# A change to a kernel

A Trainium2 kernel in raw Bass. Each change is traced through the code before it is run; then its result is given, and at the end why.

## The inputs

From the reference program:

~~~python
kernel_name = 'mk_prb_d1_jaxref_r8_8f213f'
~~~

The reference program's inputs, by name, type and shape:

~~~text
L0_attn_x: float32 [4, 1024, 128]
L0_attn_W_attn: float32 [384, 128]
L0_attn_W_proj: float32 [128, 128]
L0_attn_lora_attn_A: float32 [128, 64]
L0_attn_lora_attn_B: float32 [64, 384]
L0_attn_lora_proj_A: float32 [128, 64]
L0_attn_lora_proj_B: float32 [64, 128]
L0_attn_bn_gamma: float32 [384]
L0_attn_bn_beta: float32 [384]
L0_ffn_W_fc: float32 [512, 128]
L0_ffn_ln_w: float32 [512]
L0_ffn_ln_b: float32 [512]
L0_ffn_W_proj: float32 [128, 512]
~~~

## The kernel

This version passes the check below. Parts that the changes do not touch are left out, as marked.

~~~python
from contextlib import ExitStack
import concourse.bass as bass
from concourse import mybir
F32, F16, BF16 = mybir.dt.float32, mybir.dt.float16, mybir.dt.bfloat16
ALU = mybir.AluOpType
ACT = mybir.ActivationFunctionType
AXX = mybir.AxisListType.X
REDUCE_ABSMAX = bass.bass_isa.ReduceOp.absmax
P = 128
BATCH, T, C, R, H = 4, 1024, 128, 64, 512
TOKENS = BATCH * T
NT = TOKENS // P
GT = 4
NG = NT // GT
QT = T // P
HC = H // P
LN_EPS, BN_EPS, Q_EPS = 1e-5, 1e-5, 1e-6
XS = 16.0
# ... lines 19 to 21 left out
SLOTS = 2
MASKED = -float(2 ** 36)
ORDER = [0, 2, 4, 6, 7, 5, 3, 1]
# ... lines 25 to 30 stand in the diff
def block_kernel(nc, x_d, w_d, lora_d, out_d):
    x_v = x_d.rearrange("b (n p) c -> p (b n) c", p=P)
    out_v = out_d.rearrange("b (n p) c -> p (b n) c", p=P)
    with ExitStack() as ctx:
        def sb(name, shape, dt=F32):
            return ctx.enter_context(nc.sbuf_tensor(name, shape, dt))
        def sem(name):
            return ctx.enter_context(nc.semaphore(name))
        x_sb = sb("x_sb", [P, NT, C])
        w_sb = sb("w_sb", [P, W_COLS + N_COLS])
        lora_sb = sb("lora_sb", [R, L_END])
        ident = sb("ident", [P, P])
        ident_bf = sb("ident_bf", [P, P], BF16)
        mask_bf = sb("mask_bf", [P, P], BF16)
# ... lines 45 to 51 stand in the diff
        ln_tmp = sb("ln_tmp", [P, 3, NT])
        ln_nmean = sb("ln_nmean", [P, NT])
# ... lines 54 to 59 stand in the diff
        below = sb("below", [P, H], F16)
        wq_fc = sb("wq_fc", [P, H], F16)
        wq_pf = sb("wq_pf", [P, HC, C], F16)
        wq_pf32 = sb("wq_pf32", [P, HC, C])
        lnb_bc = sb("lnb_bc", [P, HC, P])
        lnw_abs = sb("lnw_abs", [P, 2])
        lnw_s = sb("lnw_s", [P, HC])
        ffn_scale = sb("ffn_scale", [P, 2])
        wm = sb("wm", [P, 3, C])
        wmT = sb("wmT", [P, 3 * C])
        woT = sb("woT", [P, C])
        two_proj = sb("two_proj", [P, C])
        gram = sb("gram", [P, C + 1])
# ... lines 73 to 77 left out
        amax = sb("amax", [P, 10])
        m_f = sb("m_f", [P, C + 1])
        u_f = sb("u_f", [P, C])
# ... lines 81 to 84 left out
        bias4 = sb("bias4", [P, GT, C])
        g_ring = sb("g_ring", [P, 2, GT, H])
# ... lines 87 to 91 left out
        z_hi = sb("z_hi", [P, 2, HC, GT * P], F16)
        z_lo = sb("z_lo", [P, 2, HC, GT * P], F16)
# ... lines 94 to 103 left out
        rowsum_s = sb("rowsum_s", [P, 4])
        rinv = sb("rinv", [P, 4])
        banks = ctx.enter_context(nc.psum_tensor("banks", [P, 8, 512], F32))
# ... lines 107 to 118 stand in the diff
        xn_act, xn_pool, xT_done, xhi_done, xlo_done, gram_done = (
# ... lines 120 to 125 stand in the diff
        zT_done, zhi_done, zlo_done, f_done, fout_done, fadd_done = (
            sem("zT_done"), sem("zhi_done"), sem("zlo_done"), sem("f_done"), sem("fout_done"), sem("fadd_done"))
        gram_cp, bn_z, bn_arg, bn_pow, bn_w, m_mm = (
            sem("gram_cp"), sem("bn_z"), sem("bn_arg"), sem("bn_pow"), sem("bn_w"), sem("m_mm"))
        m_abs, m_all, m_split, bias_done = sem("m_abs"), sem("m_all"), sem("m_split"), sem("bias_done")
        q_mm, qhi_done, qlo_done = sem("q_mm"), sem("qhi_done"), sem("qlo_done")
        u_mm, uhi_done, ulo_done, badd_done = sem("u_mm"), sem("uhi_done"), sem("ulo_done"), sem("badd_done")
# ... lines 133 to 138 left out
        def wait(eng, semaphore, value):
            if not isinstance(value, int) or value > 0:
                eng.wait_ge(semaphore, value)
        class Sequence:
            def __init__(self, eng, semaphore):
                self.eng, self.semaphore, self.count = eng, semaphore, 0
# ... lines 145 to 152 stand in the diff
        def tokens(n, k=1):
# ... lines 154 to 163 stand in the diff
                    sp.wait_ge(fin_done, QT * b + k + 1 + SLOTS)
                    sp.dma_start(out_v[:, row, :], x_sb[:, row, :]).then_inc(out_done, 16)
            sp.wait_ge(out_done, 16 * NT)
# ... lines 167 to 210 stand in the diff
                    pool.wait_ge(farg_done, 2 * g + half + 1)
                    seq.link(nc.gpsimd.tensor_tensor(f_r[:, u, 0, two], f_arg[:, u, 0, two], neg_half[:, 0:2], ALU.pow))
                    nc.gpsimd.tensor_tensor(f_r[:, u, 1, two], f_r[:, u, 0, two], f_arg[:, u, 1, two],
                                            ALU.mult).then_inc(fr_done, 1)
                    pool.wait_ge(fr_done, 2 * g + half + 1)
                    for t in range(2 * half, 2 if half == 0 else 3):
                        nc.gpsimd.tensor_scalar(g_ring[:, u, t, :], g_ring[:, u, t, :], f_r[:, u, 0, t:t + 1],
                                                f_r[:, u, 1, t:t + 1], ALU.mult, ALU.add).then_inc(z_pool, 1)
            def f_add(g):
                pool.wait_ge(fout_done, g + 1)
                rows = x_sb[:, GT * g:GT * (g + 1), :].rearrange("p t c -> p (t c)")
                nc.gpsimd.tensor_tensor(rows, rows, f_out[:, g % 2, :], ALU.add).then_inc(fadd_done, 1)
# ... lines 223 to 239 stand in the diff
            def exp_bias(b, k):
                n, par = QT * b + k, k % 2
                pool.wait_ge(max_done, n + 1)
                nc.gpsimd.tensor_tensor(nbias[:, par:par + 1], nmax[:, par:par + 1], amax[:, 8:9],
                                        ALU.mult).then_inc(nb_done, 1)
            def scale_sum(b, k):
                n, slot = QT * b + k, k % 4
# ... lines 247 to 258 left out
            with pool.Fori(0, BATCH - 1) as b:
                attend(b, False)
            attend(BATCH - 1, True)
# ... lines 262 to 311 stand in the diff
                nc.scalar.activation(g_ring[:, u, 3, :], g_ring[:, u, 3, :], ACT.Identity, bias=f_r[:, u, 1, 3:4],
# ... lines 313 to 342 stand in the diff
            with act.Fori(0, NG // 2) as p:
                for u in range(2):
                    g = 2 * p + u
                    act.wait_ge(q_mm, g + 1)
                    nc.scalar.activation(qT_hi[:, tokens(GT * g, GT)], banks[:, 5 + 2 * u, :], ACT.Identity,
                                         bias=amax[:, 9:10]).then_inc(qhi_done, 1)
                    act.wait_ge(u_mm, g + 1)
                    nc.scalar.activation(u_hi[:, bass.ds(GT * g, GT), :], banks[:, 6 - 6 * u, :], ACT.Copy).then_inc(uhi_done, 1)
            def exps(b, k):
                n, par, slot, width = QT * b + k, k % 2, k % 4, P * (ORDER[k] + 1)
# ... lines 353 to 384 left out
        def _(dve):
            seq = Sequence(dve, dve_seq)
            dve.sem_inc(qlo_done, SLOTS)
# ... lines 388 to 460 stand in the diff
            def f_stats(g, u):
                def stats(t):
                    dve.wait_ge(gelu_done, GT * g + t + 1)
                    seq.mark(nc.vector.bn_stats(fst[:, u, t, :], g_ring[:, u, t, :]))
                def aggregate(half):
                    for t in (2 * half, 2 * half + 1):
                        seq.mark(nc.vector.bn_aggr(f_mv[:, u, t, :], fst[:, u, t, :]))
                def arguments(half):
                    two = slice(2 * half, 2 * half + 2)
                    nc.vector.tensor_scalar(f_arg[:, u, 1, two], f_mv[:, u, two, 0], -1.0, None, ALU.mult)\
                        .then_inc(fneg_done, 1)
                    nc.vector.tensor_scalar(f_arg[:, u, 0, two], f_mv[:, u, two, 1], LN_EPS, None, ALU.add)\
                        .then_inc(farg_done, 1)
# ... lines 474 to 480 stand in the diff
                arguments(0)
                aggregate(1)
                seq.settle()
                arguments(1)
            F_STATS = 2 * GT
            def z_low(g, u):
# ... lines 487 to 497 stand in the diff
            seq.link(nc.vector.tensor_scalar(bn[:, 1, :], zb[:, :, C], 1.0 / (XS * TOKENS), None, ALU.mult))
            seq.link(nc.vector.tensor_tensor(bn[:, 2, :], bn[:, 1, :], bn[:, 1, :], ALU.mult))
            seq.link(nc.vector.scalar_tensor_tensor(bn[:, 3, :], bn[:, 0, :], 1.0 / (XS * XS * TOKENS), bn[:, 2, :],
# ... lines 501 to 506 stand in the diff
            seq.link(nc.vector.tensor_tensor(bn[:, 8, :], beta_c, bn[:, 7, :], ALU.subtract))
            seq.mark(nc.vector.tensor_tensor(bn[:, 9, 0:1], bn[:, 6, 0:1], bn[:, 6, 1:2], ALU.mult))
            nc.vector.tensor_tensor(bn[:, 10, 0:1], bn[:, 8, 0:1], bn[:, 6, 1:2], ALU.mult).then_inc(bn_w, 1)
            nc.vector.tensor_scalar(wv_scaled[:], wm[:, 2, :], bn[:, 6, 2:3], None, ALU.mult).then_inc(bn_w, 1)
# ... lines 511 to 527 stand in the diff
            seq.settle()
            seq.mark(nc.vector.reciprocal(amax[:, 6:8], amax[:, 4:6]))
            seq.mark(nc.vector.tensor_scalar(amax[:, 8:9], amax[:, 4:5], float(C) ** -0.5 / (XS * XS), None, ALU.mult))
# ... lines 531 to 535 left out
            seq.mark(nc.vector.tensor_copy(u_hi_w[:], u_f[:]))
            seq.mark(nc.vector.tensor_scalar(amax[:, 9:10], m_f[:, C:C + 1], XS, None, ALU.mult))
            seq.settle()
# ... lines 539 to 554 stand in the diff
                    g = 2 * p + u
                    dve.wait_ge(qhi_done, g + 1)
                    nc.vector.scalar_tensor_tensor(qT_lo[:, tokens(GT * g, GT)], banks[:, 5 + 2 * u, :], amax[:, 9:10],
                                                   qT_hi[:, tokens(GT * g, GT)], ALU.add, ALU.subtract).then_inc(qlo_done, 1)
# ... lines 559 to 562 left out
            def row_max(b, k):
                n, par = QT * b + k, k % 2
                dve.wait_ge(s_done, n + 1)
                nc.vector.tensor_reduce(
                    nmax[:, par:par + 1],
                    banks[:, 2 * par:2 * par + 2, :].rearrange("p a n -> p (a n)")[:, 0:P * (ORDER[k] + 1)],
                    axis=AXX, op=ALU.max, negate=True).then_inc(max_done, 1)
            def e_low(b, k):
                n, par = QT * b + k, k % 2
                dve.wait_ge(pv_done, n - 1 + SLOTS)
                for c in range(CHUNKS[k]):
                    j0, j1 = GT * c, min(GT * (c + 1), ORDER[k] + 1)
                    dve.wait_ge(ehi_done, BATCH_CHUNKS * b + CHUNK0[k] + c + 1)
                    nc.vector.scalar_tensor_tensor(eT_lo[:, par, j0:j1, :].rearrange("p j t -> p (j t)"),
                                                   banks[:, 5 + (CHUNK0[k] + c) % 2, 0:P * (j1 - j0)], ES,
                                                   eT_hi[:, par, j0:j1, :].rearrange("p j t -> p (j t)"),
                                                   ALU.mult, ALU.subtract).then_inc(elo_done, 1)
            def row_inverse(b, k):
                n, slot = QT * b + k, k % 4
                dve.wait_ge(sum_done, n + 1)
                seq.mark(nc.vector.reciprocal(rinv[:, slot:slot + 1], rowsum_s[:, slot:slot + 1]))
            def finish(b, k):
# ... lines 585 to 591 stand in the diff
            row_max(0, 0)
            row_max(0, 1)
            e_low(0, 0)
# ... lines 595 to 611 left out
            attend(BATCH - 1, True)
        @block.tensor
        def _(pe):
# ... lines 615 to 702 stand in the diff
            mm(banks[:, 7, 257:257 + C], bv_bc[:], two_proj[:], start=True, stop=False)
# ... lines 704 to 718 stand in the diff
                for u in range(2):
                    g = 2 * p + u
                    xs = tokens(GT * g, GT)
                    q_bank = banks[:, 5 + 2 * u, :]
                    pe.wait_ge(qlo_done, g - 1 + SLOTS)
                    pe.wait_ge(ulo_done, g - 1 + SLOTS)
# ... lines 725 to 727 left out
                    for t in range(GT):
                        n, to = GT * g + t, banks[:, 6 - 6 * u, tokens(t)]
                        mm(to, xT_hi[:, tokens(n)], u_hi_w[:], start=True, stop=False)
                        mm(to, xT_hi[:, tokens(n)], u_lo_w[:], start=False, stop=False)
                        last = mm(to, xT_lo[:, tokens(n)], u_hi_w[:], start=False, stop=True)
# ... lines 733 to 749 left out
            def transpose_probs(b, k):
                n, par = QT * b + k, k % 2
                pe.wait_ge(exp_done, n + 1 + SLOTS)
                for c in range(CHUNKS[k]):
                    chunk = CHUNK0[k] + c
                    pe.wait_ge(elo_done, BATCH_CHUNKS * b + chunk - 1 + SLOTS)
                    for j in range(GT * c, min(GT * (c + 1), ORDER[k] + 1)):
                        last = nc.tensor.transpose(banks[:, 5 + chunk % 2, tokens(j - GT * c)], e_ring[:, par, tokens(j)],
                                                   ident[:])
                    last.then_inc(eT_done, 1)
            def attend_values(b, k):
                n, par, blocks = QT * b + k, k % 2, ORDER[k] + 1
                pe.wait_ge(elo_done, BATCH_CHUNKS * b + CHUNK0[k] + CHUNKS[k] + SLOTS)
                pe.wait_ge(fin_done, n - 1 + SLOTS)
                to = banks[:, 4 + 3 * par, 0:C]
                for j in range(blocks):
                    vh = u_hi[:, bass.ds(QT * b + j, 1), :].rearrange("p o c -> p (o c)")
                    vl = u_lo[:, bass.ds(QT * b + j, 1), :].rearrange("p o c -> p (o c)")
                    mm(to, eT_hi[:, par, j, :], vh, start=(j == 0), stop=False)
# ... lines 769 to 774 stand in the diff
            def attend(b, last):
                for k in range(QT):
# ... lines 777 to 811 left out
~~~

## The check

Each version is built for the chip and then run in the instruction-level simulator with its race detector on. The run must end, and the outputs must be finite and agree with the reference within bounds. A version can fail by a data race, a semaphore race, a deadlock, NaN or inf, wrong values, a read of memory that it has not written, or a refusal by the build. The simulator fills memory that was never written with NaN and refuses most reads of bytes that still belong to an earlier tile.

## Change 1, to the kernel above

~~~diff
--- before.py
+++ after.py
@@ -25,6 +25,11 @@
 CHUNKS = [1 if i < GT else 2 for i in ORDER]
 CHUNK0 = [sum(CHUNKS[:k]) for k in range(QT)]
 BATCH_CHUNKS = sum(CHUNKS)
+LN_BLOCKS = [(0, 4), (4, 8), (8, 16), (16, 24), (24, 32)]
+LN_BLOCK_OF = [next(i for i, (a, b) in enumerate(LN_BLOCKS) if a <= GT * g < b) for g in range(NG)]
+XN_SLOTS = 4
+XT_BANKS = [5, 6]
+ZT_BANKS = [2, 3, 5, 6]
 W_FC, W_PF, W_QKV, W_QKVT, W_O, W_OT, W_COLS = 0, 512, 1024, 1408, 1792, 1920, 2048
 N_COLS = 2 * HC + 6
 L_AT, L_B, L_PAT, L_PB, L_END = 0, 128, 512, 640, 768
@@ -45,7 +50,7 @@
         ones = sb("ones", [P, P])
         az = sb("az", [R, 3, 3 * C])
         neg_half = sb("neg_half", [P, 2 * GT])
-        xn_ring = sb("xn_ring", [P, 2, GT, C + 1])
+        xn_ring = sb("xn_ring", [P, XN_SLOTS, GT, C + 1])
         xT_hi = sb("xT_hi", [P, TOKENS], F16)
         xT_lo = sb("xT_lo", [P, TOKENS], F16)
         ln_st = sb("ln_st", [P, NT, 6])
@@ -54,6 +59,8 @@
         ln_arg = sb("ln_arg", [P, NT])
         ln_r = sb("ln_r", [P, NT])
         ln_nb = sb("ln_nb", [P, NT])
+        table_in = sb("table_in", [P, 1])
+        table_out = sb("table_out", [P, 2])
         wabs = sb("wabs", [P, 2])
         thr = sb("thr", [P, 4])
         abs_junk = sb("abs_junk", [P, H])
@@ -107,12 +114,12 @@
         cols = w_sb[:, W_COLS:W_COLS + N_COLS]
         lnw_c, lnb_c = cols[:, 0:HC], cols[:, HC:2 * HC]
         gamma_c, beta_c = cols[:, 2 * HC:2 * HC + 3], cols[:, 2 * HC + 3:2 * HC + 6]
-        x_in = [sem(f"x_in{k}") for k in range(4)]
+        x_in = [sem(f"x_in{k}") for k in range(len(LN_BLOCKS))]
         wfc_in, w_in, lora_in = sem("wfc_in"), sem("w_in"), sem("lora_in")
         consts = sem("consts")
         dve_seq = sem("dve_seq")
         pool_seq = sem("pool_seq")
-        wabs_done, thr_sum = sem("wabs_done"), sem("thr_sum")
+        wabs_done, thr_sum, table_ready = sem("wabs_done"), sem("thr_sum"), sem("table_ready")
         wq_fc_done, wq_pf_done = sem("wq_fc_done"), sem("wq_pf_done")
         ln_stats_done, ln_nmean_done, fneg_done = sem("ln_stats_done"), sem("ln_nmean_done"), sem("fneg_done")
         ln_arg_done, ln_nb_done = sem("ln_arg_done"), sem("ln_nb_done")
@@ -120,6 +127,7 @@
             sem("xn_act"), sem("xn_pool"), sem("xT_done"), sem("xhi_done"), sem("xlo_done"), sem("gram_done"))
         prep_mm, prep_wm, woT_done, two_mm, two_done = (
             sem("prep_mm"), sem("prep_wm"), sem("woT_done"), sem("two_mm"), sem("two_done"))
+        pf32_done, lnb_done = sem("pf32_done"), sem("lnb_done")
         lnw_red, lnw_all, lnw_done = sem("lnw_red"), sem("lnw_all"), sem("lnw_done")
         h_done, gelu_done, farg_done = sem("h_done"), sem("gelu_done"), sem("farg_done")
         fr_done, z_pool, z_act = sem("fr_done"), sem("z_pool"), sem("z_act")
@@ -145,8 +153,8 @@
             def mark(self, instruction):
                 instruction.then_inc(self.semaphore, 1)
                 self.count = self.count + 1
-            def settle(self):
-                self.eng.wait_ge(self.semaphore, self.count)
+            def settle(self, running=0):
+                self.eng.wait_ge(self.semaphore, self.count - running)
             def link(self, instruction):
                 self.mark(instruction)
                 self.settle()
@@ -154,10 +162,11 @@
             return bass.ds(n * P, k * P)
         @block.sync
         def _(sp):
-            for k in range(4):
-                if k == 1:
+            for k, (first, end) in enumerate(LN_BLOCKS):
+                if k == 3:
                     sp.dma_start(w_sb[:, W_FC:W_PF], w_d[:, W_FC:W_PF]).then_inc(wfc_in, 16)
-                sp.dma_start(x_sb[:, 8 * k:8 * k + 8, :], x_v[:, 8 * k:8 * k + 8, :]).then_inc(x_in[k], 16)
+                sp.dma_start(x_sb[:, first:end, :], x_v[:, first:end, :]).then_inc(x_in[k], 16)
+            sp.dma_start(w_sb[:, W_PF:], w_d[:, W_PF:]).then_inc(w_in, 16)
             with sp.Fori(0, BATCH) as b:
                 for k in range(QT):
                     row = bass.ds(QT * b + ORDER[k], 1)
@@ -167,44 +176,49 @@
         @block.gpsimd
         def _(pool):
             seq = Sequence(pool, pool_seq)
-            nc.gpsimd.memset(ones[:], 1.0).then_inc(consts, 1)
+            pool.sem_inc(fadd_done, SLOTS)
+            nc.gpsimd.memset(table_in[:], 0.0).then_inc(table_ready, 1)
             seq.mark(nc.gpsimd.memset(neg_half[:], -0.5))
             seq.mark(nc.gpsimd.memset(ident[:], 0.0))
-            seq.mark(nc.gpsimd.memset(ident_bf[:], 0.0))
-            seq.mark(nc.gpsimd.memset(mask_bf[:], 0.0))
-            seq.mark(nc.gpsimd.memset(az[:], 0.0))
             seq.settle()
             nc.gpsimd.affine_select(out=ident[:], in_=ident[:], compare_op=ALU.not_equal, fill=1.0,
                                     base=0, pattern=[[-1, P]], channel_multiplier=1).then_inc(consts, 1)
             nc.gpsimd.memset(xn_ring[:, :, :, C:C + 1], 1.0).then_inc(consts, 1)
+            nc.gpsimd.memset(ones[:], 1.0).then_inc(consts, 1)
+            seq.mark(nc.gpsimd.memset(ident_bf[:], 0.0))
+            seq.mark(nc.gpsimd.memset(mask_bf[:], 0.0))
+            def ln_norm(k):
+                first, end = LN_BLOCKS[k]
+                block_tiles = slice(first, end)
+                pool.wait_ge(ln_arg_done, k + 1)
+                seq.link(nc.gpsimd.tensor_tensor(ln_r[:, block_tiles], ln_arg[:, block_tiles], neg_half[:, 0:end - first], ALU.pow))
+                nc.gpsimd.tensor_tensor(ln_nb[:, block_tiles], ln_nmean[:, block_tiles], ln_r[:, block_tiles],
+                                        ALU.mult).then_inc(ln_nb_done, 1)
+                pool.wait_ge(ln_nb_done, k + 1)
+                for g in range(first // GT, end // GT):
+                    wait(pool, gram_done, g + 1 - XN_SLOTS)
+                    n = GT * g + GT - 1
+                    nc.gpsimd.tensor_scalar(xn_ring[:, g % XN_SLOTS, GT - 1, 0:C], x_sb[:, n, :], ln_r[:, n:n + 1],
+                                            ln_nb[:, n:n + 1], ALU.mult, ALU.add).then_inc(xn_pool, 1)
+            ln_norm(0)
+            ln_norm(1)
+            seq.mark(nc.gpsimd.memset(az[:], 0.0))
+            ln_norm(2)
+            seq.settle()
+            pool.wait_ge(lora_in, 16)
+            for m in range(3):
+                spread = az[:, m, :].rearrange("r (i three) -> r i three", three=3)[:, :, m]
+                nc.gpsimd.tensor_copy(spread, lora_sb[:, L_AT:L_AT + C]).then_inc(consts, 1)
+            ln_norm(3)
+            pool.wait_ge(lnw_red, 1)
+            nc.gpsimd.partition_all_reduce(lnw_abs[:, 1:2], lnw_abs[:, 0:1], P, REDUCE_ABSMAX).then_inc(lnw_all, 1)
+            ln_norm(4)
             nc.gpsimd.affine_select(out=ident_bf[:], in_=ident_bf[:], compare_op=ALU.not_equal, fill=1.0,
                                     base=0, pattern=[[-1, P]], channel_multiplier=1).then_inc(consts, 1)
             nc.gpsimd.affine_select(out=mask_bf[:], in_=mask_bf[:], compare_op=ALU.is_ge, fill=MASKED,
                                     base=0, pattern=[[-1, P]], channel_multiplier=1).then_inc(consts, 1)
-            pool.wait_ge(lora_in, 16)
-            for m in range(3):
-                spread = az[:, m, :].rearrange("r (i three) -> r i three", three=3)[:, :, m]
-                nc.gpsimd.tensor_copy(spread, lora_sb[:, L_AT:L_AT + C]).then_inc(consts, 1)
-            def ln_norm(p):
-                eight = slice(8 * p, 8 * p + 8)
-                pool.wait_ge(ln_arg_done, p + 1)
-                seq.link(nc.gpsimd.tensor_tensor(ln_r[:, eight], ln_arg[:, eight], neg_half[:], ALU.pow))
-                nc.gpsimd.tensor_tensor(ln_nb[:, eight], ln_nmean[:, eight], ln_r[:, eight],
-                                        ALU.mult).then_inc(ln_nb_done, 1)
-                pool.wait_ge(ln_nb_done, p + 1)
-                for u in range(2):
-                    g = 2 * p + u
-                    wait(pool, gram_done, g - 1)
-                    for t in range(2, GT):
-                        n = GT * g + t
-                        nc.gpsimd.tensor_scalar(xn_ring[:, u, t, 0:C], x_sb[:, n, :], ln_r[:, n:n + 1],
-                                                ln_nb[:, n:n + 1], ALU.mult, ALU.add).then_inc(xn_pool, 1)
-            ln_norm(0)
-            ln_norm(1)
-            ln_norm(2)
-            pool.wait_ge(lnw_red, 1)
-            nc.gpsimd.partition_all_reduce(lnw_abs[:, 1:2], lnw_abs[:, 0:1], P, REDUCE_ABSMAX).then_inc(lnw_all, 1)
-            ln_norm(3)
+            pool.wait_ge(w_in, 16)
+            nc.gpsimd.tensor_copy(lnb_bc[:], lnb_c.unsqueeze(2).broadcast_to([P, HC, P])).then_inc(lnb_done, 1)
             def normalise(g, u):
                 for half in range(2):
                     two = slice(2 * half, 2 * half + 2)
@@ -223,17 +237,19 @@
             for g in range(NG):
                 normalise(g, g % 2)
                 if g == 0:
+                    pool.wait_ge(wq_pf_done, 1)
+                    nc.gpsimd.tensor_copy(wq_pf32[:], wq_pf[:]).then_inc(pf32_done, 1)
                     pool.wait_ge(bn_arg, 1)
                     nc.gpsimd.tensor_tensor(bn[:, 5, :], bn[:, 4, :], neg_half[:, 0:3], ALU.pow).then_inc(bn_pow, 1)
-                if g == 2:
-                    pool.wait_ge(m_abs, 1)
+                if g == 3:
+                    pool.wait_ge(m_abs, 2)
                     nc.gpsimd.partition_all_reduce(amax[:, 2:4], amax[:, 0:2], P, REDUCE_ABSMAX).then_inc(m_all, 1)
-                if g >= 2:
-                    f_add(g - 2)
-            f_add(NG - 2)
-            f_add(NG - 1)
+                if g >= 3:
+                    f_add(g - 3)
+            for g in range(NG - 3, NG):
+                f_add(g)
             with pool.Fori(0, NG) as g:
-                pool.wait_ge(fadd_done, g + 1)
+                pool.wait_ge(fadd_done, g + 1 + SLOTS)
                 pool.wait_ge(bias_done, GT)
                 nc.gpsimd.tensor_tensor(x_sb[:, bass.ds(GT * g, GT), :], x_sb[:, bass.ds(GT * g, GT), :], bias4[:],
                                         ALU.add).then_inc(badd_done, 1)
@@ -262,50 +278,64 @@
         @block.scalar
         def _(act):
             act.dma_start(lora_sb[:], lora_d[:, :]).then_inc(lora_in, 16)
-            act.dma_start(w_sb[:, W_PF:], w_d[:, W_PF:]).then_inc(w_in, 16)
             act.sem_inc(exp_done, SLOTS)
-            act.wait_ge(wfc_in, 16)
-            nc.scalar.activation(abs_junk[:], w_sb[:, W_FC:W_FC + H], ACT.Abs, accum_out=wabs[:, 0:1]).then_inc(wabs_done, 1)
-            act.wait_ge(w_in, 16)
-            act.wait_ge(wabs_done, 1)
-            nc.scalar.activation(abs_junk[:], w_sb[:, W_PF:W_PF + H], ACT.Abs, accum_out=wabs[:, 1:2]).then_inc(wabs_done, 1)
-            def ln_norm(g, u):
-                act.wait_ge(ln_nb_done, g // 2 + 1)
-                wait(act, gram_done, g - 1)
-                for t in range(2):
+            act.wait_ge(table_ready, 1)
+            nc.scalar.activation(table_out[:, 0:1], table_in[:], ACT.Gelu).then_inc(table_ready, 1)
+            def weight_sum(k, col, arrived):
+                act.wait_ge(arrived, 16)
+                wait(act, wabs_done, k)
+                nc.scalar.activation(abs_junk[:], w_sb[:, col:col + H], ACT.Abs, accum_out=wabs[:, k:k + 1]).then_inc(wabs_done, 1)
+            def ln_norm(g):
+                act.wait_ge(ln_nb_done, LN_BLOCK_OF[g] + 1)
+                wait(act, gram_done, g + 1 - XN_SLOTS)
+                for t in range(GT - 1):
                     n = GT * g + t
-                    nc.scalar.activation(xn_ring[:, u, t, 0:C], x_sb[:, n, :], ACT.Identity,
+                    nc.scalar.activation(xn_ring[:, g % XN_SLOTS, t, 0:C], x_sb[:, n, :], ACT.Identity,
                                          bias=ln_nb[:, n:n + 1], scale=ln_r[:, n:n + 1]).then_inc(xn_act, 1)
-            def x_hi(g, u):
+            def x_hi(g):
                 act.wait_ge(xT_done, g + 1)
-                nc.scalar.activation(xT_hi[:, tokens(GT * g, GT)], banks[:, 5 + u, :], ACT.Copy).then_inc(xhi_done, 1)
-            ln_norm(0, 0)
-            for g in range(1, NG):
-                ln_norm(g, g % 2)
-                x_hi(g - 1, (g - 1) % 2)
-                if g == 4:
-                    act.wait_ge(prep_mm, 3)
-                    nc.scalar.activation(wmT[:], banks[:, 0, 0:3 * C], ACT.Copy).then_inc(prep_wm, 1)
-                    nc.scalar.activation(wm[:].rearrange("p j c -> p (j c)"), banks[:, 1, 0:3 * C], ACT.Copy).then_inc(prep_wm, 1)
-                    nc.scalar.activation(woT[:], banks[:, 2, 0:C], ACT.Copy).then_inc(woT_done, 1)
-            x_hi(NG - 1, 1)
+                nc.scalar.activation(xT_hi[:, tokens(GT * g, GT)], banks[:, XT_BANKS[g % 2], :], ACT.Copy).then_inc(xhi_done, 1)
+            def gelu(g, u, t):
+                act.wait_ge(h_done, GT * g + t + 1)
+                if t == 0:
+                    wait(act, zT_done, HC * (g - 1))
+                nc.scalar.activation(g_ring[:, u, t, :], banks[:, t % 2, :], ACT.Gelu, scale=1.0 / XS).then_inc(gelu_done, 1)
+            ln_norm(0)
+            ln_norm(1)
+            x_hi(0)
+            ln_norm(2)
+            x_hi(1)
+            weight_sum(0, W_FC, wfc_in)
+            ln_norm(3)
+            x_hi(2)
+            ln_norm(4)
+            x_hi(3)
+            weight_sum(1, W_PF, w_in)
+            ln_norm(5)
+            x_hi(4)
+            act.wait_ge(prep_mm, 2)
+            nc.scalar.activation(wmT[:], banks[:, 2, 0:3 * C], ACT.Copy).then_inc(prep_wm, 1)
+            nc.scalar.activation(woT[:], banks[:, 3, 0:C], ACT.Copy).then_inc(woT_done, 1)
+            ln_norm(6)
+            x_hi(5)
+            ln_norm(7)
+            gelu(0, 0, 0)
+            x_hi(6)
+            gelu(0, 0, 1)
+            x_hi(7)
+            gelu(0, 0, 2)
+            gelu(0, 0, 3)
+            act.wait_ge(prep_mm, 3)
+            nc.scalar.activation(wm[:].rearrange("p j c -> p (j c)"), banks[:, 4, 0:3 * C], ACT.Copy).then_inc(prep_wm, 1)
             act.wait_ge(two_mm, 1)
-            nc.scalar.activation(two_proj[:], banks[:, 4, 0:C], ACT.Copy).then_inc(two_done, 1)
-            def gelus(g, u):
-                for t in range(GT):
-                    n = GT * g + t
-                    act.wait_ge(h_done, n + 1)
-                    if t == 0:
-                        wait(act, zT_done, HC * (g - 1))
-                    nc.scalar.activation(g_ring[:, u, t, :], banks[:, t % 2, :], ACT.Gelu,
-                                         scale=1.0 / XS).then_inc(gelu_done, 1)
+            nc.scalar.activation(two_proj[:], banks[:, 3, 0:C], ACT.Copy).then_inc(two_done, 1)
             def z_high(g, u):
                 for c in range(HC):
                     act.wait_ge(zT_done, HC * g + c + 1)
                     if c == 0:
                         wait(act, f_done, g - 1)
                         act.wait_ge(lnw_done, 1)
-                    nc.scalar.activation(z_hi[:, u, c, :], banks[:, 2 + c % 2, :], ACT.Copy,
+                    nc.scalar.activation(z_hi[:, u, c, :], banks[:, ZT_BANKS[c], :], ACT.Copy,
                                          scale=lnw_s[:, c:c + 1]).then_inc(zhi_done, 1)
             def z_norm(g, u):
                 act.wait_ge(fr_done, 2 * g + 2)
@@ -313,30 +343,30 @@
                                      scale=f_r[:, u, 0, 3:4]).then_inc(z_act, 1)
             def f_scaled(g, u):
                 act.wait_ge(f_done, g + 1)
-                wait(act, fadd_done, g - 1)
+                act.wait_ge(fadd_done, g - 1 + SLOTS)
                 nc.scalar.activation(f_out[:, u, :], banks[:, 4, :], ACT.Copy, scale=ffn_scale[:, 0:1]).then_inc(fout_done, 1)
-            gelus(0, 0)
+            def ffn_step(g, u):
+                gelu(g, u, 0)
+                gelu(g, u, 1)
+                if not isinstance(g, int) or g >= 3:
+                    f_scaled(g - 3, 1 - u)
+                gelu(g, u, 2)
+                gelu(g, u, 3)
+                z_high(g - 1, 1 - u)
+                z_norm(g, u)
             z_norm(0, 0)
-            gelus(1, 1)
-            z_high(0, 0)
-            z_norm(1, 1)
-            gelus(2, 0)
-            z_high(1, 1)
-            z_norm(2, 0)
+            ffn_step(1, 1)
+            ffn_step(2, 0)
             act.wait_ge(m_mm, 1)
             for t in range(GT):
                 nc.scalar.activation(bias4[:, t, :], banks[:, 7, 257:257 + C], ACT.Copy).then_inc(bias_done, 1)
-            f_scaled(0, 0)
-            def ffn_step(g, u):
-                gelus(g, u)
-                z_high(g - 1, 1 - u)
-                z_norm(g, u)
-                f_scaled(g - 2, u)
             with act.Fori(1, 3) as p:
                 ffn_step(2 * p + 1, 1)
                 ffn_step(2 * p + 2, 0)
             ffn_step(7, 1)
+            f_scaled(5, 1)
             z_high(7, 1)
+            nc.scalar.activation(table_out[:, 1:2], table_in[:], ACT.Exp).then_inc(table_ready, 1)
             f_scaled(6, 0)
             f_scaled(7, 1)
             act.wait_ge(m_split, 1)
@@ -388,73 +418,67 @@
             dve.sem_inc(ulo_done, SLOTS)
             dve.sem_inc(fin_done, SLOTS)
             dve.sem_inc(elo_done, SLOTS)
-            def ln_stats(p, step):
-                for n in (8 * p + 2 * step, 8 * p + 2 * step + 1):
-                    nc.vector.bn_stats(ln_st[:, n, :], x_sb[:, n, :]).then_inc(ln_stats_done, 1)
-            def ln_moments(p, step):
-                eight = slice(8 * p, 8 * p + 8)
-                diff, total, mean2 = ln_tmp[:, 0, eight], ln_tmp[:, 1, eight], ln_tmp[:, 2, eight]
+            def ln_stats(n):
+                nc.vector.bn_stats(ln_st[:, n, :], x_sb[:, n, :]).then_inc(ln_stats_done, 1)
+            def ln_moments(k, step):
+                first, end = LN_BLOCKS[k]
+                at = slice(first, end)
+                diff, total, mean2 = ln_tmp[:, 0, at], ln_tmp[:, 1, at], ln_tmp[:, 2, at]
                 if step == 0:
-                    dve.wait_ge(ln_stats_done, 8 * (p + 1))
-                    seq.mark(nc.vector.tensor_tensor(diff, ln_st[:, eight, 1], ln_st[:, eight, 4], ALU.subtract))
-                    seq.mark(nc.vector.tensor_tensor(total, ln_st[:, eight, 2], ln_st[:, eight, 5], ALU.add))
-                    seq.mark(nc.vector.tensor_tensor(mean2, ln_st[:, eight, 1], ln_st[:, eight, 4], ALU.add))
+                    dve.wait_ge(ln_stats_done, end)
+                    seq.mark(nc.vector.tensor_tensor(diff, ln_st[:, at, 1], ln_st[:, at, 4], ALU.subtract))
+                    seq.mark(nc.vector.tensor_tensor(total, ln_st[:, at, 2], ln_st[:, at, 5], ALU.add))
+                    seq.mark(nc.vector.tensor_tensor(mean2, ln_st[:, at, 1], ln_st[:, at, 4], ALU.add))
                 if step == 1:
                     seq.settle()
                     seq.mark(nc.vector.tensor_tensor(diff, diff, diff, ALU.mult))
-                    nc.vector.tensor_scalar(ln_nmean[:, eight], mean2, -0.5, None, ALU.mult).then_inc(ln_nmean_done, 1)
+                    nc.vector.tensor_scalar(ln_nmean[:, at], mean2, -0.5, None, ALU.mult).then_inc(ln_nmean_done, 1)
                 if step == 2:
                     seq.settle()
                     seq.mark(nc.vector.scalar_tensor_tensor(total, diff, C / 4.0, total, ALU.mult, ALU.add))
                 if step == 3:
                     seq.settle()
-                    nc.vector.tensor_scalar(ln_arg[:, eight], total, 1.0 / (C * XS * XS), LN_EPS / (XS * XS),
+                    nc.vector.tensor_scalar(ln_arg[:, at], total, 1.0 / (C * XS * XS), LN_EPS / (XS * XS),
                                             ALU.mult, ALU.add).then_inc(ln_arg_done, 1)
             def x_low(g):
                 dve.wait_ge(xhi_done, g + 1)
-                nc.vector.tensor_tensor(xT_lo[:, tokens(GT * g, GT)], banks[:, 5 + g % 2, :],
+                nc.vector.tensor_tensor(xT_lo[:, tokens(GT * g, GT)], banks[:, XT_BANKS[g % 2], :],
                                         xT_hi[:, tokens(GT * g, GT)], ALU.subtract).then_inc(xlo_done, 1)
             def threshold(k):
                 dve.wait_ge(thr_sum, k + 1)
-                seq.link(nc.vector.tensor_scalar(thr[:, 2 * k:2 * k + 1], banks[:, 4 - k, 0:1], 0.5 / (H * C), 0.5 * Q_EPS,
+                seq.link(nc.vector.tensor_scalar(thr[:, 2 * k:2 * k + 1], banks[:, 4 - 2 * k, 0:1], 0.5 / (H * C), 0.5 * Q_EPS,
                                                  ALU.mult, ALU.add))
                 seq.link(nc.vector.tensor_scalar(thr[:, 2 * k + 1:2 * k + 2], thr[:, 2 * k:2 * k + 1], -1.0, None, ALU.mult))
             def quantise(k, src, dst):
                 seq.link(nc.vector.tensor_scalar(below[:], src, thr[:, 2 * k + 1:2 * k + 2], None, ALU.is_lt))
                 return nc.vector.scalar_tensor_tensor(dst, src, thr[:, 2 * k:2 * k + 1], below[:], ALU.is_gt, ALU.subtract)
-            for p in range(4):
-                dve.wait_ge(x_in[p], 16)
+            for k, (first, end) in enumerate(LN_BLOCKS):
+                dve.wait_ge(x_in[k], 16)
+                for n in range(first, end):
+                    ln_stats(n)
                 for step in range(4):
-                    ln_stats(p, step)
-                    if p > 1:
-                        ln_moments(p - 1, step)
-                if p == 0:
-                    for step in range(4):
-                        ln_moments(0, step)
-                if p == 1:
+                    ln_moments(k, step)
+                if k == 2:
+                    x_low(0)
+                    x_low(1)
                     threshold(0)
                     quantise(0, w_sb[:, W_FC:W_FC + H], wq_fc[:]).then_inc(wq_fc_done, 1)
+                if k == 3:
+                    x_low(2)
                     dve.wait_ge(w_in, 16)
                     nc.vector.tensor_reduce(lnw_abs[:, 0:1], lnw_c, axis=AXX, op=ALU.max,
                                             apply_absolute_value=True).then_inc(lnw_red, 1)
-                if p >= 2:
-                    x_low(2 * p - 4)
-                    x_low(2 * p - 3)
-            for step in range(4):
-                ln_moments(3, step)
+            x_low(3)
+            x_low(4)
             threshold(1)
-            seq.mark(quantise(1, w_sb[:, W_PF:W_PF + H], wq_pf32[:].rearrange("p k c -> p (k c)")))
-            x_low(4)
-            seq.settle()
-            nc.vector.tensor_copy(wq_pf[:], wq_pf32[:]).then_inc(wq_pf_done, 1)
+            quantise(1, w_sb[:, W_PF:W_PF + H], wq_pf[:].rearrange("p k c -> p (k c)")).then_inc(wq_pf_done, 1)
+            x_low(5)
             dve.wait_ge(lnw_all, 1)
             seq.link(nc.vector.tensor_scalar(ffn_scale[:, 0:1], lnw_abs[:, 1:2], 1.0 / ZS, 1e-30, ALU.mult, ALU.max))
             seq.mark(nc.vector.reciprocal(ffn_scale[:, 1:2], ffn_scale[:, 0:1]))
-            x_low(5)
+            x_low(6)
             seq.settle()
             nc.vector.tensor_scalar(lnw_s[:], lnw_c, ffn_scale[:, 1:2], None, ALU.mult).then_inc(lnw_done, 1)
-            seq.mark(nc.vector.tensor_copy(lnb_bc[:], lnb_c.unsqueeze(2).broadcast_to([P, HC, P])))
-            x_low(6)
             x_low(7)
             dve.wait_ge(gram_done, NG)
             nc.vector.tensor_copy(gram[:], banks[:, 7, 0:C + 1]).then_inc(gram_cp, 1)
@@ -474,7 +498,7 @@
                 stats(0)
                 stats(1)
                 stats(2)
-                seq.settle()
+                seq.settle(1)
                 stats(3)
                 aggregate(0)
                 seq.settle()
@@ -487,11 +511,11 @@
                 wait(dve, f_done, g - 1)
                 for c in range(HC):
                     dve.wait_ge(zhi_done, HC * g + c + 1)
-                    nc.vector.scalar_tensor_tensor(z_lo[:, u, c, :], banks[:, 2 + c % 2, :], lnw_s[:, c:c + 1],
+                    nc.vector.scalar_tensor_tensor(z_lo[:, u, c, :], banks[:, ZT_BANKS[c], :], lnw_s[:, c:c + 1],
                                                    z_hi[:, u, c, :], ALU.mult, ALU.subtract).then_inc(zlo_done, 1)
             f_stats(0, 0)
             dve.wait_ge(bn_z, 1)
-            zb = banks[:, 5, 0:3 * (C + 1)].rearrange("p (j c) -> p j c", j=3)
+            zb = banks[:, 7, 0:3 * (C + 1)].rearrange("p (j c) -> p j c", j=3)
             for j in range(3):
                 seq.link(nc.vector.tensor_tensor_reduce(out=bn_prod[:], in0=zb[:, j, 0:C], in1=wm[:, j, :], scale=1.0, scalar=0.0,
                                                         op0=ALU.mult, op1=ALU.add, accum_out=bn[:, 0, j:j + 1]))
@@ -501,6 +525,7 @@
                                                     ALU.mult, ALU.subtract))
             nc.vector.tensor_scalar(bn[:, 4, :], bn[:, 3, :], 0.0, BN_EPS, ALU.max, ALU.add).then_inc(bn_arg, 1)
             f_stats(1, 1)
+            z_low(0, 0)
             dve.wait_ge(bn_pow, 1)
             seq.link(nc.vector.tensor_tensor(bn[:, 6, :], gamma_c, bn[:, 5, :], ALU.mult))
             seq.link(nc.vector.tensor_tensor(bn[:, 7, :], bn[:, 1, :], bn[:, 6, :], ALU.mult))
@@ -511,17 +536,24 @@
             nc.vector.tensor_copy(bv_bc[:], bn[:, 8, 2:3].broadcast_to([P, P])).then_inc(bn_w, 1)
             seq.settle()
             nc.vector.tensor_scalar(wq_scaled[:], wm[:, 0, :], bn[:, 9, 0:1], None, ALU.mult).then_inc(bn_w, 1)
-            z_low(0, 0)
+            f_stats(2, 0)
+            z_low(1, 1)
             dve.wait_ge(m_mm, 1)
             seq.mark(nc.vector.tensor_copy(m_f[:], banks[:, 7, 0:C + 1]))
             seq.mark(nc.vector.tensor_copy(u_f[:], banks[:, 7, C + 1:2 * C + 1]))
             seq.settle()
-            seq.mark(nc.vector.tensor_reduce(amax[:, 0:1], m_f[:], axis=AXX, op=ALU.max, apply_absolute_value=True))
-            seq.mark(nc.vector.tensor_reduce(amax[:, 1:2], u_f[:], axis=AXX, op=ALU.max, apply_absolute_value=True))
-            seq.settle()
-            nc.vector.tensor_copy(amax[:, 0:2], amax[:, 0:2]).then_inc(m_abs, 1)
-            f_stats(2, 0)
-            z_low(1, 1)
+            nc.vector.tensor_reduce(amax[:, 0:1], m_f[:], axis=AXX, op=ALU.max, apply_absolute_value=True).then_inc(m_abs, 1)
+            nc.vector.tensor_reduce(amax[:, 1:2], u_f[:], axis=AXX, op=ALU.max, apply_absolute_value=True).then_inc(m_abs, 1)
+            start = seq.count
+            with dve.Fori(1, 3) as p:
+                seq.count = start + 2 * F_STATS * (p - 1)
+                f_stats(2 * p + 1, 1)
+                z_low(2 * p, 0)
+                f_stats(2 * p + 2, 0)
+                z_low(2 * p + 1, 1)
+            seq.count = start + 4 * F_STATS
+            f_stats(7, 1)
+            z_low(6, 0)
             dve.wait_ge(m_all, 1)
             seq.mark(nc.vector.tensor_scalar(amax[:, 4:5], amax[:, 2:3], 1.0, 1.0 / MS, ALU.max, ALU.mult))
             seq.mark(nc.vector.tensor_scalar(amax[:, 5:6], amax[:, 3:4], 1e-30, 1.0 / MS, ALU.max, ALU.mult))
@@ -539,16 +571,6 @@
             seq.mark(nc.vector.tensor_scalar(amax[:, 7:8], amax[:, 7:8], XS * ES, None, ALU.mult))
             seq.link(nc.vector.tensor_tensor(m_lo[:], m_f[:, 0:C], m_hi[:], ALU.subtract))
             nc.vector.tensor_tensor(u_lo_w[:], u_f[:], u_hi_w[:], ALU.subtract).then_inc(m_split, 1)
-            start = seq.count
-            with dve.Fori(1, 3) as p:
-                seq.count = start + 2 * F_STATS * (p - 1)
-                f_stats(2 * p + 1, 1)
-                z_low(2 * p, 0)
-                f_stats(2 * p + 2, 0)
-                z_low(2 * p + 1, 1)
-            seq.count = start + 4 * F_STATS
-            f_stats(7, 1)
-            z_low(6, 0)
             z_low(7, 1)
             with dve.Fori(0, NG // 2) as p:
                 for u in range(2):
@@ -585,7 +607,7 @@
                 n, slot = QT * b + k, k % 4
                 seq.settle()
                 dve.wait_ge(pv_done, n + 1 + SLOTS)
-                dve.wait_ge(badd_done, NG)
+                dve.wait_ge(badd_done, 2 * (b + 1))
                 row = x_sb[:, bass.ds(QT * b + ORDER[k], 1), :].rearrange("p o c -> p (o c)")
                 nc.vector.scalar_tensor_tensor(row, banks[:, 4 + 3 * (k % 2), 0:C], rinv[:, slot:slot + 1], row,
                                                ALU.mult, ALU.add).then_inc(fin_done, 1)
@@ -615,88 +637,92 @@
             mm = nc.tensor.matmul
             pe.sem_inc(eT_done, SLOTS)
             pe.sem_inc(pv_done, SLOTS)
-            pe.wait_ge(consts, 1)
-            pe.wait_ge(wabs_done, 1)
-            mm(banks[:, 4, 0:1], ones[:], wabs[:, 0:1], start=True, stop=True).then_inc(thr_sum, 1)
-            def ln_products(g, u, first):
-                pe.wait_ge(xn_act, 2 * (g + 1))
-                pe.wait_ge(xn_pool, 2 * (g + 1))
+            def ln_products(g):
+                slot = g % XN_SLOTS
+                pe.wait_ge(xn_act, (GT - 1) * (g + 1))
+                pe.wait_ge(xn_pool, g + 1)
                 wait(pe, xlo_done, g - 1)
                 for t in range(GT):
-                    last = nc.tensor.transpose(banks[:, 5 + u, tokens(t)], xn_ring[:, u, t, 0:C], ident[:])
+                    last = nc.tensor.transpose(banks[:, XT_BANKS[g % 2], tokens(t)], xn_ring[:, slot, t, 0:C], ident[:])
                 last.then_inc(xT_done, 1)
                 for t in range(GT):
-                    last = mm(banks[:, 7, 0:C + 1], xn_ring[:, u, t, 0:C], xn_ring[:, u, t, :], start=(first and t == 0),
-                              stop=(isinstance(g, int) and g == NG - 1 and t == GT - 1))
+                    last = mm(banks[:, 7, 0:C + 1], xn_ring[:, slot, t, 0:C], xn_ring[:, slot, t, :],
+                              start=(g == 0 and t == 0), stop=(g == NG - 1 and t == GT - 1))
                 last.then_inc(gram_done, 1)
-            pe.wait_ge(w_in, 16)
-            pe.wait_ge(consts, 8)
-            pe.wait_ge(lora_in, 16)
-            for m in range(3):
-                mm(banks[:, 0, 0:3 * C], lora_sb[:, L_B + C * m:L_B + C * (m + 1)], az[:, m, :], start=(m == 0), stop=False)
-            mm(banks[:, 0, 0:3 * C], ident[:], w_sb[:, W_QKVT:W_QKVT + 3 * C], start=False, stop=True).then_inc(prep_mm, 1)
-            for j in range(3):
-                to = banks[:, 1, C * j:C * (j + 1)]
-                for m in range(3):
-                    mm(to, az[:, m, C * j:C * (j + 1)], lora_sb[:, L_B + C * m:L_B + C * (m + 1)], start=(m == 0), stop=False)
-                last = mm(to, ident[:], w_sb[:, W_QKV + C * j:W_QKV + C * (j + 1)], start=False, stop=True)
-            last.then_inc(prep_mm, 1)
-            mm(banks[:, 2, 0:C], lora_sb[:, L_PB:L_PB + C], lora_sb[:, L_PAT:L_PAT + C], start=True, stop=False)
-            mm(banks[:, 2, 0:C], ident[:], w_sb[:, W_OT:W_OT + C], start=False, stop=True).then_inc(prep_mm, 1)
-            pe.wait_ge(wabs_done, 2)
-            mm(banks[:, 3, 0:1], ones[:], wabs[:, 1:2], start=True, stop=True).then_inc(thr_sum, 1)
-            for g in range(NG):
-                ln_products(g, g % 2, g == 0)
-            pe.wait_ge(woT_done, 1)
-            pe.wait_ge(wq_fc_done, 1)
-            mm(banks[:, 4, 0:C], w_sb[:, W_O:W_O + C], woT[:], start=True, stop=True).then_inc(two_mm, 1)
-            pe.wait_ge(wq_fc_done, 1)
-            def ffn_up(g):
-                for t in range(GT):
+            def ffn_up(g, tiles):
+                for t in tiles:
                     n = GT * g + t
                     wait(pe, gelu_done, n - 1)
                     mm(banks[:, t % 2, :], xT_hi[:, tokens(n)], wq_fc[:], start=True, stop=False)
                     mm(banks[:, t % 2, :], xT_lo[:, tokens(n)], wq_fc[:], start=False, stop=True).then_inc(h_done, 1)
-            def z_transposes(g, u, chunks):
-                for c in chunks:
-                    if c == 0:
-                        pe.wait_ge(z_pool, 3 * (g + 1))
-                        pe.wait_ge(z_act, g + 1)
-                    wait(pe, zlo_done, HC * g + c - 1)
+            pe.wait_ge(consts, 3)
+            ln_products(0)
+            ln_products(1)
+            ln_products(2)
+            pe.wait_ge(wabs_done, 1)
+            mm(banks[:, 4, 0:1], ones[:], wabs[:, 0:1], start=True, stop=True).then_inc(thr_sum, 1)
+            ln_products(3)
+            ln_products(4)
+            pe.wait_ge(w_in, 16)
+            pe.wait_ge(lora_in, 16)
+            pe.wait_ge(consts, 6)
+            for m in range(3):
+                mm(banks[:, 2, 0:3 * C], lora_sb[:, L_B + C * m:L_B + C * (m + 1)], az[:, m, :], start=(m == 0), stop=False)
+            mm(banks[:, 2, 0:3 * C], ident[:], w_sb[:, W_QKVT:W_QKVT + 3 * C], start=False, stop=True).then_inc(prep_mm, 1)
+            mm(banks[:, 3, 0:C], lora_sb[:, L_PB:L_PB + C], lora_sb[:, L_PAT:L_PAT + C], start=True, stop=False)
+            mm(banks[:, 3, 0:C], ident[:], w_sb[:, W_OT:W_OT + C], start=False, stop=True).then_inc(prep_mm, 1)
+            ln_products(5)
+            pe.wait_ge(wabs_done, 2)
+            pe.wait_ge(prep_wm, 1)
+            mm(banks[:, 2, 0:1], ones[:], wabs[:, 1:2], start=True, stop=True).then_inc(thr_sum, 1)
+            ln_products(6)
+            pe.wait_ge(wq_fc_done, 1)
+            ffn_up(0, (0, 1))
+            ln_products(7)
+            for j in range(3):
+                last = nc.tensor.transpose(banks[:, 4, tokens(j)], wmT[:, tokens(j)], ident[:])
+            last.then_inc(prep_mm, 1)
+            ffn_up(0, (2, 3))
+            pe.wait_ge(woT_done, 1)
+            mm(banks[:, 3, 0:C], w_sb[:, W_O:W_O + C], woT[:], start=True, stop=True).then_inc(two_mm, 1)
+            ffn_up(1, (0, 1))
+            pe.wait_ge(gram_cp, 1)
+            for j in range(3):
+                last = mm(banks[:, 7, (C + 1) * j:(C + 1) * (j + 1)], wmT[:, C * j:C * (j + 1)], gram[:], start=True, stop=True)
+            last.then_inc(bn_z, 1)
+            pe.wait_ge(xlo_done, NG)
+            def z_transposes(g, u):
+                pe.wait_ge(z_pool, 3 * (g + 1))
+                pe.wait_ge(z_act, g + 1)
+                for c in range(HC):
+                    wait(pe, zlo_done, HC * (g - 1) + c + 1)
                     for t in range(GT):
-                        last = nc.tensor.transpose(banks[:, 2 + c % 2, tokens(t)], g_ring[:, u, t, tokens(c)], ident[:])
+                        last = nc.tensor.transpose(banks[:, ZT_BANKS[c], tokens(t)], g_ring[:, u, t, tokens(c)], ident[:])
                     last.then_inc(zT_done, 1)
-            def ffn_down(g, u, tiles):
-                for t in tiles:
-                    if t == 0:
-                        pe.wait_ge(zlo_done, HC * (g + 1))
-                        wait(pe, fout_done, g)
+            def ffn_down(g, u):
+                pe.wait_ge(zlo_done, HC * (g + 1))
+                wait(pe, fout_done, g)
+                for t in range(GT):
                     for c in range(HC):
                         mm(banks[:, 4, tokens(t)], z_hi[:, u, c, tokens(t)], wq_pf[:, c, :], start=(c == 0), stop=False)
                         last = mm(banks[:, 4, tokens(t)], z_lo[:, u, c, tokens(t)], wq_pf[:, c, :],
                                   start=False, stop=(c == HC - 1))
-                    if t == GT - 1:
-                        last.then_inc(f_done, 1)
+                last.then_inc(f_done, 1)
             def ffn_step(g, u):
-                ffn_up(g)
-                z_transposes(g - 1, 1 - u, (0, 1))
-                ffn_down(g - 2, u, (0, 1))
-                z_transposes(g - 1, 1 - u, (2,))
-                ffn_down(g - 2, u, (2,))
-                z_transposes(g - 1, 1 - u, (3,))
-                ffn_down(g - 2, u, (3,))
-            pe.wait_ge(xlo_done, NG)
+                ffn_up(g, (2, 3))
+                z_transposes(g - 1, 1 - u)
+                ffn_up(g + 1, (0, 1))
+                ffn_down(g - 2, u)
+            ffn_up(1, (2, 3))
+            pe.wait_ge(two_done, 1)
             pe.wait_ge(prep_wm, 2)
-            ffn_up(0)
-            pe.wait_ge(gram_cp, 1)
-            for j in range(3):
-                last = mm(banks[:, 5, (C + 1) * j:(C + 1) * (j + 1)], wmT[:, C * j:C * (j + 1)], gram[:], start=True, stop=True)
-            last.then_inc(bn_z, 1)
-            ffn_up(1)
-            pe.wait_ge(two_done, 1)
             pe.wait_ge(wq_pf_done, 1)
-            z_transposes(0, 0, range(HC))
+            z_transposes(0, 0)
+            ffn_up(2, (0, 1))
+            ffn_step(2, 0)
             pe.wait_ge(bn_w, 4)
+            pe.wait_ge(pf32_done, 1)
+            pe.wait_ge(lnb_done, 1)
             mm(banks[:, 7, 0:C], wq_scaled[:], wm[:, 1, :], start=True, stop=True)
             mm(banks[:, 7, C:C + 1], wm[:, 1, :], bn[:, 10, 0:1], start=True, stop=True)
             mm(banks[:, 7, C + 1:2 * C + 1], wv_scaled[:], two_proj[:], start=True, stop=True)
@@ -704,15 +730,15 @@
             for c in range(HC):
                 last = mm(banks[:, 7, 257:257 + C], lnb_bc[:, c, :], wq_pf32[:, c, :], start=False, stop=(c == HC - 1))
             last.then_inc(m_mm, 1)
-            ffn_step(2, 0)
             with pe.Fori(1, 3) as p:
                 ffn_step(2 * p + 1, 1)
                 ffn_step(2 * p + 2, 0)
-            ffn_step(7, 1)
-            z_transposes(7, 1, (0, 1))
-            ffn_down(6, 0, range(GT))
-            z_transposes(7, 1, (2, 3))
-            ffn_down(7, 1, range(GT))
+            ffn_up(7, (2, 3))
+            z_transposes(6, 0)
+            ffn_down(5, 1)
+            z_transposes(7, 1)
+            ffn_down(6, 0)
+            ffn_down(7, 1)
             pe.wait_ge(m_split, 1)
             pe.wait_ge(bias_done, GT)
             with pe.Fori(0, NG // 2) as p:
@@ -769,6 +795,7 @@
                     mm(to, eT_hi[:, par, j, :], vl, start=False, stop=False)
                     last = mm(to, eT_lo[:, par, j, :], vh, start=False, stop=(j == blocks - 1))
                 last.then_inc(pv_done, 1)
+            pe.wait_ge(consts, 8)
             scores(0, 0)
             scores(0, 1)
             transpose_probs(0, 0)
~~~

### Trace

1. Hunks in order.
- Constants: `LN_BLOCKS` (4, 4, 8, 8, 8 tiles), `XN_SLOTS = 4`, `XT_BANKS`, `ZT_BANKS = [2, 3, 5, 6]`.
- Buffers and semaphores: `xn_ring` has four slots; `table_in`, `table_out`, fifth `x_in`, `table_ready`, `pf32_done`, `lnb_done`; `settle(running)`.
- SP: five x loads, w_pf load moved here from ACT.
- Pool: constants reordered, `ln_norm(k)` per block, one tile of four, `lnb_bc` and `wq_pf32` copies, `f_add` lag 3, `fadd_done` biased by `SLOTS`.
- ACT: table warm-ups, weight sums, `wmT`/`woT`/`wm`/`two_proj` copies from banks 2, 3, 4, 3, gelus interleaved, `f_scaled` lag 3.
- DVE: statistics per block, threshold banks 4 and 2, `quantise(1)` straight to F16, `settle(1)`, zb in bank 7, m_abs by two increments, m_split after `z_low(6, 0)`, `badd_done` at `2 * (b + 1)`.
- PE: new preamble, `wm` made by transposing `wmT`, bn matmuls in bank 7, waits moved, `consts` 8 before the scores.

2. Constants on Pool. PE waits `consts` 3: ident, the ones column, `ones`. The next increments are the three az copies (6), then ident_bf and mask_bf (8). The memsets of ident_bf, mask_bf and az precede a `seq.link` or `seq.settle` ahead of their later use. `neg_half` is 2*GT = 8 wide and the widest block is 8. Closed.

3. LN ring. Is a slot overwritten early? For g = 4 the wait is gram_done >= 1, for g = 7 it is 4; slot g%4 was last read by group g-4, whose gram follows its transposes. PE waits xn_act 3(g+1) and xn_pool g+1, matching 3 ACT tiles and 1 Pool tile. Bank reuse has xlo_done g-1. `ln_stats_done` at `end` is cumulative: 4, 8, 16, 24, 32.

4. Does the preamble deadlock? DVE in k = 2 waits x_hi(0), x_hi(1), then thr_sum 1. ACT reaches weight_sum(0) after x_hi(1); PE reaches the sum after ln_products(2), which needs ln_norm(2) and x_low(0). ACT ln_norm(4) needs block 3, whose moments precede x_low(2). PE thr_sum 2 needs wabs 2 and prep_wm 1, both earlier on ACT than ln_norm(6). ACT gelu(0,0,0) needs h_done 1, issued by PE before ln_products(7). No cycle.

5. Banks in the preamble.
- Bank 2: the wmT product is read before prep_wm 1, then the second threshold sum, then z chunk 0 after `wq_pf_done`.
- Bank 3: woT, then two_mm after `woT_done`, then z after `two_done`.
- Bank 4: threshold(0) is read before `wq_fc_done`, which PE waits on before the wm transposes; ffn_down comes after `prep_wm` 2.
- Bank 7: gram, copied before `gram_cp`, then zb, then m_mm after `bn_w` 4.
All ordered.

6. wm itself: a new writer time for a buffer with readers on DVE and PE. ACT writes it late:
`gelu(0, 0, 3)`, `act.wait_ge(prep_mm, 3)`, `nc.scalar.activation(wm[:]..., banks[:, 4, 0:3 * C], ACT.Copy).then_inc(prep_wm, 1)`, the second prep_wm increment.
The first reader is DVE: `f_stats(0, 0)`, `dve.wait_ge(bn_z, 1)`, then `tensor_tensor_reduce(... in1=wm[:, j, :] ...)`. Does bn_z imply prep_wm 2?
PE before the bn_z matmuls waits: prep_wm 1, woT_done, gelu_done 3 and 4 (ffn_up(1,(0,1)), n = 4 and 5), and gram_cp. The removed `pe.wait_ge(prep_wm, 2)`, formerly ahead of these matmuls, now stands after `last.then_inc(bn_z, 1)`, beside `two_done`.

7. Is there another path? gelu_done 4 is raised by gelu(0,0,3), the ACT instruction before the wm copy, so it proves nothing about the copy. woT_done is earlier still. gram_cp comes from DVE after x_low(7), hence x_hi(7), again earlier on ACT. DVE's own waits in f_stats(0,0) reach gelu_done 4 only. lnw_all and thr_sum lead back to Pool and earlier ACT work. No printed line orders the wm write before the DVE read. The architecture page of the Trainium skill says engines run in parallel and synchronise only through semaphores. So the write of wm by ACT and the read by DVE are unordered on every schedule, whichever lands first. If the read came first it would find unwritten bytes; in time the copy probably lands first, since DVE must do four bn_stats, aggregates and wait for PE.

8. PE reads of wm in m_mm come after prep_wm 2: fine. `wv_scaled` and `wq_scaled` on DVE read wm as well. They follow `z_low(0, 0)`, whose zhi_done leads through zT_done to PE's prep_wm 2 wait, so only the three tensor_tensor_reduce reads are exposed.

9. Remaining places. z bank reuse waits HC*(g-1)+c+1, exact for one bank per chunk. q_mm writes bank 5 after ffn_down(7), which waits zlo_done 32, so z_low(7) has read banks 5 and 6. f_scaled(g-3) for g = 3: fadd_done >= 1, met by the bias of 2; g = 7 scales 4, then 5, 6, 7. f_add lag 3 covers 0..4, then 5..7. Steps 3 to 7 show no wait cycle: f_scaled(g-3) needs ffn_down(g-3), issued in PE step g-1.

10. `settle(1)` after stats(2) guarantees stats 0 and 1, which aggregate(0) reads; the following full settle covers 2 and 3. The loop count is 4 * 8 = 32 marks, matching `4 * F_STATS`. badd_done 2(b+1) covers groups 2b and 2b+1, the rows of batch b. pf32_done and lnb_done precede m_mm. These close.

11. Weighing: one fault, the wm read on DVE with the ordering wait moved behind bn_z. It exists on every schedule and the race detector should name it. Forecast: a data race on `wm`.

Verdict before the run: it fails with a data race (chance of passing: 5 in 100).

### Result

The version failed with a data race.

~~~text
RaceCondition: Single-core race (core 0)
READ(wm) without proper synchronization with prior op WRITE(wm) which is Activation instruction #43, but this READ is only synchronized with Activation instructions through #42.
Prior Instruction I-570 : ACT Activation wait:S[prep_mm]>=3 out=[dt.float32@wm_set:[[384, 128], [1, 384]]] in=[dt.float32@banks_set+2048:[[4096, 128], [1, 384]], 0, 1, 0] func=ActivationFunctionType.Copy  update:S[prep_wm]++1
Current Instruction I-1143 : DVE TENSOR_TENSOR_REDUCE wait:S[bn_z]>=1 out=[dt.float32@bn_prod_set:[[128, 128], [1, 128]], dt.float32@bn_set:[[42, 128], [1, 1]]] in=[dt.float32@banks_set+3584:[[4096, 128], [1, 128]], dt.float32@wm_set:[[384, 128], [1, 128]], 0, 1] isa_opcode=174 verify=True op_name=TENSOR_TENSOR_REDUCE rd1_en=True subdim=0 shape=CustomDveShape.TTSS imm2=0.0 row=1 perf_max=0 stateful=False 
~~~

## Trying a fix

Steps 6 and 7 found this fault. The write is Activation instruction #43, the `wm` copy that raises `prep_wm` to 2; the DVE read waits only for `bn_z`, which covers ACT through #42. A `prep_wm` wait on the reader supplies the edge and leaves PE's order as changed.

~~~diff
--- before.py
+++ after.py
@@ -516,4 +516,5 @@
             f_stats(0, 0)
             dve.wait_ge(bn_z, 1)
+            dve.wait_ge(prep_wm, 2)
             zb = banks[:, 7, 0:3 * (C + 1)].rearrange("p (j c) -> p j c", j=3)
             for j in range(3):
~~~

The second `prep_wm` increment belongs to the `wm` copy itself, so all three reductions and the later scaled copies on DVE follow it. A cycle is the new risk: the copy needs `prep_mm` 3 and the four gelus of group 0, whose PE matmuls precede the `bn_z` ones and need nothing later from DVE. No count changes. A second fault hidden behind this race, in the many moved bank and ring waits, remains the main doubt. Chance of passing: 84 in 100.

The patched version failed with a data race.

~~~text
PsumBankConflict: PSUM bank conflict (core 0): Activation READ(banks) and the earlier DVE READ(banks) both use PSUM bank 7, partitions 0-31, and nothing orders them: the earlier instruction is DVE instruction #152 and engine Activation is only synchronized with DVE instructions through #146. Two engines may not access one 2048-byte PSUM bank within the same 32-partition quadrant at the same time, reads included and whether or not their bytes overlap (here partitions 0-127 on DVE and 0-127 on Activation): the bank is one single-ported RAM per partition and the hardware does not arbitrate. On trn2 the NEFF runs to completion and NRT reports TRAINIUM_NC_ERROR_TYPE_PSUM_COLLISION (NRT_EXEC_COMPLETED_WITH_ERR, code 1004), a colliding read can return corrupted data and a colliding Activation or DVE write is mostly dropped; measured for every pairing of a PE write, an Activation read or write and a DVE read or write in one block, clean across quadrants and across banks. Order the two with a semaphore wait, or put them on different banks. (neuron-cc's scheduler fences such pairs, in a pass c
~~~

### A second try, on top of the first

The `wm` race is gone, and a fault it hid shows: Activation's `bias4` read and DVE #152 both use bank 7. `m_mm` releases both engines and orders neither. Counting on from #146, the last `arguments(1)` of `f_stats(2, 0)`, `z_low(1, 1)` is #147 to #150, the `m_f` copy #151, the `u_f` copy #152. ACT knows DVE through #146 by `z_norm(2, 0)`, which waits `fr_done` 6. Before the change those copies stood ahead of `f_stats(2, 0)`, so that wait covered them; the change moved `f_stats(2, 0)` and `z_low(1, 1)` in front. ACT needs an edge from the copies: `m_abs` rises only after the `seq.settle()` behind both. Waiting there keeps DVE's new order. The other printed ACT and DVE pairs on one bank have `xhi_done`, `zhi_done`, `qhi_done` or PE steps between.

~~~diff
--- before.py
+++ after.py
@@ -359,4 +359,5 @@
             ffn_step(2, 0)
             act.wait_ge(m_mm, 1)
+            act.wait_ge(m_abs, 2)
             for t in range(GT):
                 nc.scalar.activation(bias4[:, t, :], banks[:, 7, 257:257 + C], ACT.Copy).then_inc(bias_done, 1)
~~~

Both bank 7 copies on DVE finish before `m_abs` moves, so the four `bias4` reads follow them. The value 2 is the final count, so no later increment can disturb the wait. No cycle arises: up to `m_abs`, DVE needs the gelus and `z_high(1, 1)` work that ACT has issued before this wait, plus `m_mm` and `bn_pow`, which do not need `bias4`. A third fault further on, in the reordered loops or the attention phase, is the remaining risk. Chance of passing: 83 in 100.

The patched version passed the check.

The patched version passes: the simulator finds no race, bank conflict or deadlock, though it was not run on a chip. Both waits cure their faults in the program's order and keep the change's DVE order. `m_abs` 1 would already follow both copies; 2 also holds the four `bias4` copies, and the ACT work after them, behind two reductions. Moving `pe.wait_ge(prep_wm, 2)` before the `bn_z` matmuls is another place for the first.

## Why change 1 failed

The rule for `wm` comes from the message and from the Trainium skill's architecture page: engines run in parallel and only semaphores order them. In the passing kernel, `pe.wait_ge(prep_wm, 2)` stood before `ffn_up(0)`, so `bn_z` carried the order to DVE. The added `dve.wait_ge(prep_wm, 2)` makes the reader wait for the writer's completion. A chip is exposed too: if the read wins, it takes stale `wm` bytes. How often that happens is not run.

The second fault falls under another rule, from its message and the Trainium skill's PSUM page: two engines may not access one bank in the same 32-partition quadrant at the same time, reads against reads included. One semaphore that releases both readers is therefore not enough, even though `bias4` takes other columns than `m_f` and `u_f`. In the passing kernel `z_norm(2, 0)` on ACT followed both DVE copies and protected the `bias4` reads.

The trace in hindsight. The forecast was right about the first message, but the weighing in step 11, "one fault", was wrong. Steps 6 and 7 decided it: they follow `prep_wm` and `gelu_done` to the instruction before the copy. Step 8 rightly limits the exposure to the three reductions.

The trace named no second fault. Step 5 closes with "All ordered", which is false: it stops at the bank 7 writers and does not test the reads behind `m_mm`. DVE's copies into `m_f` and `u_f` and ACT's copies into `bias4` read that bank with no order between them, and the run after the first try reported it. The first message settles the `wm` race only; the pass of the patched version bears out in the simulator that steps 4 and 9 hide no deadlock.

To carry over. When a wait is moved below the increment that other engines rely on, list every reader that received its ordering through that increment. Check that the semaphore values still reaching that reader cover the writer itself, not just the instruction before it. When work is moved ahead of a PSUM read, check also that every access of another engine to that bank in the same quadrant, read or write, keeps an order with it.
